# A change to a kernel

A Trainium2 kernel in Tile. Each change is traced through the code before it is run; then its result is given, and at the end why.

## The inputs

The reference program's inputs, by name, type and shape:

~~~text
x: float32 [8, 256, 256]
ctx_768: float32 [8, 256, 192]
L0_attn_W_qkvb: float32 [256, 3088]
L0_attn_W_o: float32 [1024, 256]
L0_attn_ln_g: float32 [256]
L0_attn_ln_b: float32 [256]
L0_xattn_Wq: float32 [256, 1024]
L0_xattn_Wk: float32 [192, 1024]
L0_xattn_Wv: float32 [192, 1024]
L0_xattn_Wout: float32 [1024, 256]
L0_xattn_bout: float32 [256]
L0_ffn_router_w: float32 [256, 8]
L0_ffn_w1: float32 [8, 256, 1024]
L0_ffn_w2: float32 [8, 1024, 256]
~~~

## The kernel

This version passes the check below. Parts that the changes do not touch are left out, as marked.

~~~python
from contextlib import ExitStack
import concourse.bass as bass
import concourse.tile as tile
from concourse import mybir
from concourse.masks import make_identity
from concourse._compat import with_exitstack
F32 = mybir.dt.float32
F32R = mybir.dt.float32r
I32 = mybir.dt.int32
AF = mybir.ActivationFunctionType
ALU = mybir.AluOpType
AX = mybir.AxisListType
PSUM = bass.MemoryType.PSUM
DRAM = bass.MemoryType.DRAM
P = 128
EPS = 1e-5
D_BUFS = 3
KV_AT = 9
MIX_AT = 1.5
FIN_AT = 1.5
EXPAND = 2
T_LAG = 3
A_LAG = 4
O_LAG = 6
P_BUFS = 3
PE_EVERY = 1000
@with_exitstack
def decoder_layer(
    ctx: ExitStack,
    tc: tile.TileContext,
    x: bass.AP,
    ctx_768: bass.AP,
    w_qkvb: bass.AP,
    w_o: bass.AP,
    ln_g: bass.AP,
# ... lines 36 to 45 left out
):
    nc = tc.nc
    T, S, D = x.shape
    GR = S // P
    GT = T * P
    NT = T * S
    DC = D // P
    H, HD = 16, 64
    HE = w_qkvb.shape[1] // H
    HH = H // 4
    HW = HH * HD
    XH, XD = 8, 128
    CC = 96
    E, _, F = w1.shape
    FC = F // P
    CAP = NT // E
    G = NT // P
    NJ = NT // P
    J = P // T
    NI = P // J
    const = ctx.enter_context(tc.tile_pool(name="const", bufs=1))
    ident = const.tile([P, P], F32, name="ident")
    make_identity(nc, ident)
    minus = const.tile([P, P], F32R, name="minus")
    nc.vector.tensor_scalar(minus, ident, -1.0, None, ALU.mult)
    eps = const.tile([P, 1], F32, name="eps")
    nc.gpsimd.memset(eps, EPS)
    same = const.tile([P, J], F32, name="same")
    nc.gpsimd.memset(same, 0.0)
    for k in range(T):
        nc.gpsimd.affine_select(
            out=same, in_=same, compare_op=ALU.not_equal, fill=1.0,
            base=-J * k, pattern=[[-1, J]], channel_multiplier=1,
        )
    dram = ctx.enter_context(tc.tile_pool(name="dram", bufs=1, space=DRAM))
    RW = 2 * D + 2
    slots = dram.tile([E * CAP, RW], F32, name="slots")
    qd = dram.tile([XH, P, 2, NT], F32, name="qd")
    kd = dram.tile([XH, P, 2, 2, 4, 256], F32, name="kd")
    vd = dram.tile([XH, NJ, 2, P, XD], F32, name="vd")
    md = dram.tile([4 * GR, T, P, HH * T], F32, name="md")
    res = ctx.enter_context(tc.tile_pool(name="res", bufs=1))
    xr = res.tile([P, G, D], F32, name="xr")
    small = ctx.enter_context(tc.tile_pool(name="small", bufs=4))
    rw = res.tile([P, DC, E], F32, name="rw")
    mv3 = res.tile([P, G, 2], F32, name="mv3")
    scores = res.tile([P, G, E], F32, name="scores")
    token = res.tile([P, G], I32, name="token")
    nc.gpsimd.iota(token, pattern=[[P, G]], base=0, channel_multiplier=1)
    spare = res.tile([P, G], F32, name="spare")
    nc.vector.tensor_scalar(spare, token, float(E * CAP), None, ALU.add)
    enum_i = res.tile([P, G, E], I32, name="enum_i")
    nc.gpsimd.iota(enum_i, pattern=[[0, G], [1, E]], base=-E, channel_multiplier=0)
    enum = res.tile([P, G, E], F32, name="enum")
    nc.vector.tensor_copy(enum, enum_i)
    before = const.tile([P, 2, P], F32, name="before")
    nc.gpsimd.memset(before, 1.0)
    nc.gpsimd.affine_select(
        out=before[:, 0, :], in_=before[:, 0, :], compare_op=ALU.is_gt, fill=0.0,
        base=0, pattern=[[1, P]], channel_multiplier=-1,
    )
    def statistics(src, n):
        mv = small.tile([P, n, 2], F32, tag="mv", name="mv")
        for i in range(n):
            st = small.tile([P, 6], F32, tag="st", name="st")
            nc.vector.bn_stats(st, src[:, i, :])
            nc.vector.bn_aggr(mv[:, i, :], st)
        inverse_root(mv)
        return mv
    def inverse_root(mv):
        n = mv.shape[1]
        sd = small.tile([P, n], F32, tag="sd", name="sd")
        nc.scalar.activation(sd, mv[:, :, 1], AF.Sqrt, bias=eps)
        nc.vector.reciprocal(mv[:, :, 1], sd)
    def normalise(dst, src, mv, i):
        nc.vector.tensor_scalar(dst, src, mv[:, i, 0:1], mv[:, i, 1:2], ALU.subtract, ALU.mult)
    def split(hi, lo, src, scale=None):
        if scale is None:
            nc.scalar.copy(hi, src)
            nc.vector.tensor_tensor(lo, src, hi, ALU.subtract)
        else:
            nc.scalar.mul(hi, src, scale)
            nc.vector.scalar_tensor_tensor(lo, src, scale, hi, ALU.mult, ALU.subtract)
    def split_product(hi, lo, ps):
        nc.scalar.copy(hi, ps)
        nc.tensor.matmul(ps, minus, hi, start=False, stop=True, skip_group_check=True)
        nc.scalar.copy(lo, ps)
    def product(dst, lhs, rhs, start=True, stop=True):
        n = len(lhs)
        for i, ((ah, al), (bh, bl)) in enumerate(zip(lhs, rhs)):
            nc.tensor.matmul(dst, ah, bh, start=(start and i == 0), stop=False)
            nc.tensor.matmul(dst, ah, bl, start=False, stop=False)
            nc.tensor.matmul(dst, al, bh, start=False, stop=(stop and i == n - 1))
    with ExitStack() as l1:
        b1 = l1.enter_context(tc.tile_pool(name="b1", bufs=1))
        ps_m = l1.enter_context(tc.tile_pool(name="ps_m", bufs=2, space=PSUM))
        ps_t = l1.enter_context(tc.tile_pool(name="ps_t", bufs=1, space=PSUM))
        ps_f = l1.enter_context(tc.tile_pool(name="ps_f", bufs=3, space=PSUM))
        ps_k = l1.enter_context(tc.tile_pool(name="ps_k", bufs=2, space=PSUM))
        for t in range(T):
            (nc.sync, nc.scalar)[t % 2].dma_start(xr[:, t, :], x[t, 0:P, :])
        w_h = w_qkvb.rearrange("(c p) (h e) -> p c h e", p=P, e=HE)
        def load_weights(hh, kinds):
            parts = []
            for name, off, queues in kinds:
                hi = b1.tile([P, DC, HW], F32R, tag=f"w{name}h", name=f"w{name}h")
                lo = b1.tile([P, DC, HW], F32R, tag=f"w{name}l", name=f"w{name}l")
                ws = b1.tile([P, DC, HH, HD], F32, tag=f"ws{name}", name=f"ws{name}")
                for c in range(DC):
                    queues[c].dma_start(ws[:, c], w_h[:, c, hh * HH : (hh + 1) * HH, off : off + HD])
                split(hi, lo, ws.rearrange("p c h d -> p c (h d)"))
                parts.append((hi, lo))
            return parts
        both = (nc.sync, nc.scalar)
        KQ = (("k", HD, both), ("q", 0, both))
        V = (("v", 2 * HD, (nc.sync, nc.sync)),)
        wb_s = b1.tile([P, DC, H], F32, name="wb_s")
        for c in range(DC):
            nc.gpsimd.dma_start(wb_s[:, c, :], w_h[:, c, :, 3 * HD])
        wb = b1.tile([P, DC, 2, H], F32R, name="wb")
        split(wb[:, :, 0, :], wb[:, :, 1, :], wb_s)
        def transposed(dst_h, dst_l, src):
            tp = ps_t.tile([P, 4, P], F32, tag="tp", name="tp")
            for c in range(DC):
                nc.tensor.transpose(tp[:, c, :], src[:, c * P : (c + 1) * P], ident)
            split(dst_h, dst_l, tp[:, 0:DC, :])
        norms = {}
        def first_norm(g):
            mv = b1.tile([P, T, 2], F32, tag="mv1", name="mv1", bufs=2)
            for t in range(T):
                st = small.tile([P, 6], F32, tag="st", name="st")
                nc.vector.bn_stats(st, xr[:, g * T + t, :])
                nc.vector.bn_aggr(mv[:, t, :], st)
            inverse_root(mv)
            hTh = b1.tile([P, DC, GT], F32R, tag="hTh", name="hTh", bufs=2)
            hTl = b1.tile([P, DC, GT], F32R, tag="hTl", name="hTl", bufs=2)
            beta = b1.tile([P, T, H], F32, tag="beta", name="beta", bufs=2)
            norms[g] = (mv, hTh, hTl, beta)
            yield 0.1
            for t in range(T):
                hs = b1.tile([P, D], F32, tag="h", name="h", bufs=2)
                normalise(hs, xr[:, g * T + t, :], mv, t)
                tok = slice(t * P, (t + 1) * P)
                transposed(hTh[:, :, tok], hTl[:, :, tok], hs)
                yield 0.25
            for t in range(T):
                tok = slice(t * P, (t + 1) * P)
                bp = ps_f.tile([P, 512], F32, tag="f", name="bp")
                for c in range(DC):
                    nc.tensor.matmul(
                        bp[:, 0 : 2 * H], hTh[:, c, tok], wb[:, c].rearrange("p a h -> p (a h)"),
                        start=(c == 0), stop=False,
                    )
                for c in range(DC):
                    nc.tensor.matmul(bp[:, 0:H], hTl[:, c, tok], wb[:, c, 0, :], start=False, stop=(c == DC - 1))
                nc.vector.tensor_reduce(
                    beta[:, T - 1 - t, :], bp[:, 0 : 2 * H].rearrange("p (a h) -> p h a", a=2), AX.X, ALU.add
                )
                yield 0.45
            nc.vector.tensor_scalar(beta, beta, -1.0, 87.0, ALU.mult, ALU.min)
            nc.scalar.activation(beta, beta, AF.Exp)
            nc.vector.tensor_scalar(beta, beta, 1.0, None, ALU.add)
            nc.vector.reciprocal(beta, beta)
            yield 0.1
        def keys_values():
            with ExitStack() as kv:
                kp = kv.enter_context(tc.tile_pool(name="kv", bufs=1))
                ctx_rows = ctx_768.rearrange("b s c -> (b s) c").rearrange("(j p) c -> p j c", p=P)
                W4 = 4 * XD
                NH = NJ // 2
                def weights(w, name, hq):
                    hi = kp.tile([CC, 2, W4], F32R, tag=f"{name}h", name=f"{name}h")
                    lo = kp.tile([CC, 2, W4], F32R, tag=f"{name}l", name=f"{name}l")
                    for c in range(2):
                        ws = kp.tile([CC, W4], F32, tag="wst", name="wst")
                        nc.sync.dma_start(ws, w[c * CC : (c + 1) * CC, hq * W4 : (hq + 1) * W4])
                        split(hi[:, c, :], lo[:, c, :], ws)
                    return hi, lo
                for half in range(2):
                    cT = [kp.tile([CC, 2, NH * P], F32R, tag=f"cT{lev}", name=f"cT{lev}") for lev in "hl"]
                    for j in range(0, NH, 4):
                        cs = kp.tile([P, 4, 2 * CC], F32, tag="cs", name="cs")
                        j0 = half * NH + j
                        nc.sync.dma_start(cs, ctx_rows[:, j0 : j0 + 4, :])
                        for c in range(2):
                            tp = ps_k.tile([P, 4, P], F32, tag="f", name="tp")
# ... lines 232 to 240 left out
                    for hq in range(XH // 4):
                        wkh, wkl = weights(wk, "wk", hq)
                        wvh, wvl = weights(wv, "wv", hq)
                        for a in range(4):
                            cols = slice(a * XD, (a + 1) * XD)
                            for b in range(2):
# ... lines 247 to 250 left out
                                ps = ps_k.tile([P, 512], F32, tag="f", name="ps")
# ... lines 252 to 254 left out
                                ev = kp.tile([P, 2, 512], F32R, tag="ev", name="ev", bufs=2)
# ... lines 256 to 261 left out
                        for j in range(NH):
                            keys = slice(j * P, (j + 1) * P)
                            ps = ps_k.tile([P, 512], F32, tag="f", name="ps")
# ... lines 265 to 268 left out
                            ev = kp.tile([P, 2, 512], F32R, tag="ev", name="ev", bufs=2)
# ... lines 270 to 276 left out
        def make_steps(c, t, st):
# ... lines 278 to 280 left out
            qt = b1.tile([P, 2, HW], F32, tag="qt", name="qt", bufs=2)
            for dst, (wh, wl), row, first in ((kt, st["w"][0], 2 * T - 2 - t, 1), (qt, st["w"][1], t, 0)):
                ps = ps_m.tile([P, 2, HW], F32, tag="mm", name="mm")
# ... lines 284 to 289 left out
                e = b1.tile([P, 2, HW], F32, tag="e", name="e", bufs=2)
# ... lines 291 to 297 left out
        def dots(t, st):
            for r in (t, t + 1):
                for row, n, other in (
                    (2 * T - 1 - r, r, st["k"][:, T - 1 - r, :]), (r, r + 1, st["q"][:, r - t, :])
                ):
                    for s in range(0, n, 4):
                        m = min(4, n - s)
                        steps = slice(T - s - m, T - s)
                        prod = b1.tile([P, 4, HW], F32, tag="prod", name="prod", bufs=3)
# ... lines 307 to 314 left out
        def solve(c, st):
# ... lines 316 to 319 left out
            w = b1.tile([P, T, HH], F32, tag="w", name="w")
# ... lines 321 to 326 left out
            xs = b1.tile([P, 2 * T, T, HH], F32, tag="xs", name="xs")
            nc.vector.memset(xs, 0.0)
            nc.vector.memset(xs.rearrange("p a b h -> p (a b) h")[:, T * T : 2 * T * T : T + 1, :], 1.0)
            tmp = b1.tile([P, 9 * 4 * HH], F32, tag="tmp", name="tmp")
# ... lines 331 to 340 left out
            mo = b1.tile([P, T, HH, T], F32, tag="mo", name="mo")
            nc.vector.tensor_copy(mo, xs[:, 0:T, ::-1, :].rearrange("p t r h -> p r h t"))
            nc.sync.dma_start(md[c].rearrange("r p x -> p r x"), mo.rearrange("p r h t -> p r (h t)"))
            mc = b1.tile([P, NI, HH * T], F32, tag="mc", name="mc", bufs=2)
# ... lines 345 to 349 left out
        def mix(c, st, ap):
# ... lines 351 to 353 left out
            A = HW // P
            wo = ap.tile([P, A, D], F32, tag="wo", name="wo")
            nc.sync.dma_start(wo, w_o.rearrange("(c p) d -> p c d", p=P)[:, hh * A : (hh + 1) * A, :])
            loT = ap.tile([P, A, GT], F32, tag="loT", name="loT")
            loT_v = loT.rearrange("p a (x i) -> p a x i", i=NI)
            for i in range(0, NI, 2):
                ps = ps_f.tile([P, 2, HW], F32, tag="f", name="ps")
# ... lines 361 to 365 left out
                v = ap.tile([P, 2, HW], F32, tag="v", name="v", bufs=2)
                nc.scalar.copy(v, ps)
                mx = ap.tile([P, 2, HH, P], F32, tag="mx", name="mx", bufs=1)
# ... lines 369 to 376 left out
                op = ps_f.tile([P, 2, A, P], F32, tag="f", name="op")
# ... lines 378 to 388 left out
            if first:
                sums[g] = ap.tile([P, T, D], F32, tag="hs", name="hs")
            for t in range(0, T, 2):
                ps = ps_f.tile([P, 2, D], F32, tag="f", name="ps")
# ... lines 393 to 402 left out
        def finish(g, ap):
            rows = ap.tile([P, 3, D], F32, tag="rows", name="rows")
# ... lines 405 to 418 left out
            hTh = b1.tile([P, DC, GT], F32R, tag="hTh", name="h2Th", bufs=2)
            hTl = b1.tile([P, DC, GT], F32R, tag="hTl", name="h2Tl", bufs=2)
            for t in range(T):
                h2 = b1.tile([P, D], F32, tag="h", name="h2", bufs=2)
# ... lines 423 to 429 left out
            for h in range(XH):
                ws = ap.tile([P, DC, XD], F32, tag="wqs", name="wqs")
                nc.sync.dma_start(ws, wq_v[:, :, h * XD : (h + 1) * XD])
                wh = ap.tile([P, DC, XD], F32R, tag="wqh", name="wqh")
                wl = ap.tile([P, DC, XD], F32R, tag="wql", name="wql")
                split(wh, wl, ws, 1.5 * XD ** -0.5)
                for b in range(GT // 512):
                    cols = slice(b * 512, (b + 1) * 512)
                    ps = ps_k.tile([P, 512], F32, tag="f", name="ps")
# ... lines 439 to 442 left out
                    ev = ap.tile([P, 2, 512], F32R, tag="qv", name="qv", bufs=2)
                    split_product(ev[:, 0, :], ev[:, 1, :], ps)
                    q0 = g * GT + b * 512
                    nc.sync.dma_start(qd[h, :, :, q0 : q0 + 512], ev.bitcast(F32))
                    yield 1.35
        def run(gen):
            for _ in gen:
                pass
        def at(priority, gen):
            here = tc.cur_priority
            tc.cur_priority = priority
            run(gen)
            tc.cur_priority = here
        run(first_norm(0))
        for t in range(T):
            (nc.sync, nc.scalar)[t % 2].dma_start(xr[:, T + t, :], x[t, P : 2 * P, :])
        empty = b1.tile([P, RW], F32, tag="prod", name="empty", bufs=3)
        nc.gpsimd.memset(empty, 0.0)
        nc.gpsimd.memset(empty[:, RW - 1 :].bitcast(I32), NT)
        nc.sync.dma_start(
            slots.rearrange("(p a) w -> p a w", p=P), empty.unsqueeze(1).to_broadcast([P, E * CAP // P, RW])
        )
        nc.sync.dma_start(rw, router_w.rearrange("(c p) e -> p c e", p=P))
        base = tc.cur_priority
        CH = 1000
        ap = l1.enter_context(tc.tile_pool(name="ap", bufs=1))
        at(base + int(KV_AT * CH), keys_values())
        for c in range(len(chunks)):
            tc.cur_priority = base + c * CH
            st = {"w": load_weights(chunks[c][1], KQ) if c == 0 or chunks[c][1] != chunks[c - 1][1] else st["w"]}
            st["k"] = b1.tile([P, T, HW], F32, tag="k", name="k", bufs=2)
            st["z"] = b1.tile([P, 2 * T, HH], F32, tag="z", name="z", bufs=2)
            st["c"] = b1.tile([P, 2 * T, T, HH], F32, tag="cg", name="cg", bufs=2)
            nc.gpsimd.memset(st["c"], 0.0)
            for t in range(0, T, 2):
                make_steps(c, t, st)
# ... lines 479 to 486 left out
    with ExitStack() as l2:
        p2 = l2.enter_context(tc.tile_pool(name="l2", bufs=2))
        ps_s = l2.enter_context(tc.tile_pool(name="ps_s", bufs=3, space=PSUM))
        ps_a = l2.enter_context(tc.tile_pool(name="ps_a", bufs=2, space=PSUM))
        NB = 4
        NQ = 2 * P
        wout_v = wout.rearrange("(h p) d -> p h d", p=P)
        blocks = [(g, h, b) for g in range(GR) for h in range(XH) for b in range(T // 2)]
        NBL = len(blocks)
# ... lines 496 to 498 left out
        def load_keys(g, h):
            ks = []
            for b in range(NB):
                k = p2.tile([P, 2, 512], F32R, tag="k", name="k", bufs=5)
                nc.scalar.dma_start(
                    k.rearrange("p l (f x) -> p l f x", f=2).bitcast(F32), kd[h, :, :, :, b, :]
                )
                ks.append(k)
            heads[(g, h)] = [ks, None, None]
        def load_values(g, h):
            vs = []
            for c in range(NB):
                v = p2.tile([P, 4, 2, XD], F32R, tag="v", name="v", bufs=5)
                nc.scalar.dma_start(
                    v.bitcast(F32), vd[h, 4 * c : 4 * c + 4].rearrange("a l p d -> p a l d")
                )
                vs.append(v)
            ws = p2.tile([P, D], F32, tag="wos", name="wos", bufs=1)
            nc.scalar.dma_start(ws, wout_v[:, h, :])
            wh = p2.tile([P, D], F32R, tag="woh", name="woh", bufs=1)
            wl = p2.tile([P, D], F32R, tag="wol", name="wol", bufs=1)
            nc.gpsimd.tensor_copy(wh, ws)
            nc.gpsimd.tensor_tensor(wl, ws, wh, ALU.subtract)
            heads[(g, h)][1:] = [vs, (wh, wl)]
        def load_queries(g, h, b):
            q = p2.tile([P, 2, 2 * NQ], F32R, tag="q", name="q", bufs=2)
            q0 = g * GT + b * NQ
            nc.scalar.dma_start(q.bitcast(F32), qd[h, :, :, q0 : q0 + 2 * NQ])
            for o in range(2):
                queries[(g, h, b + o)] = q[:, :, o * NQ : (o + 1) * NQ]
        rows = {}
        def logits(u, i):
            blk, o = divmod(u, 2)
            g, h, b = blocks[blk]
            if i == 0:
                rows[u] = ([], small.tile([P, 2], F32, tag="mx", name="mx"))
# ... lines 535 to 537 left out
            if i % 2 == 0:
                sp.append(ps_s.tile([P, 1024], F32, tag="s", name="s"))
# ... lines 540 to 543 left out
        def greatest(u, half):
            sp, mx = rows[u]
            nc.vector.tensor_reduce(mx[:, half : half + 1], sp[half], AX.X, ALU.max)
            if half == 1:
                nm = small.tile([P, 1], F32, tag="nm", name="nm")
                nc.vector.tensor_scalar(nm, mx[:, 0:1], mx[:, 1:2], -1.0, ALU.max, ALU.mult)
                rows[u] = (sp, nm, small.tile([P, 2], F32, tag="sm", name="sm"))
        weights = {}
        def softmax(u, half):
            sp, nm, sm = rows[u]
            blk, o = divmod(u, 2)
            if blk not in weights:
                weights[blk] = p2.tile([P, 2, 2048], F32, tag="pe", name="pe", bufs=P_BUFS)
            pe = weights[blk][:, o, :]
            if on_pe[blk]:
                dst = pe.rearrange("p (j b k) -> p b j k", b=NB, k=32)[:, 2 * half : 2 * half + 2]
                src = sp[half].rearrange("p (b j k) -> p b j k", b=2, k=32)
            else:
                dst, src = pe[:, half * 1024 : (half + 1) * 1024], sp[half]
            nc.scalar.activation(dst, src, AF.Exp, bias=nm, accum_out=sm[:, half : half + 1])
        scales = {}
        def row_sums(u):
            sm = rows.pop(u)[2]
            rs = small.tile([P, 1], F32, tag="rs", name="rs", bufs=16)
            nc.vector.tensor_reduce(rs, sm, AX.X, ALU.add)
            nc.vector.reciprocal(rs, rs)
            scales[u] = rs
        spread = {}
        def shuffle(blk):
            if on_pe[blk]:
                return
            pe = weights.pop(blk).rearrange("p o (b x) -> p o b x", b=NB)
            d = p2.tile([P, 2, NB, 512], F32, tag="d", name="d", bufs=D_BUFS)
            for a in range(NB):
                for b in range(NB):
                    nc.sync.dma_start(d[b * 32 : (b + 1) * 32, :, a, :], pe[a * 32 : (a + 1) * 32, :, b, :])
            spread[blk] = d
        turned = {}
        def turn(blk, c):
            hi = p2.tile([P, 2, NQ], F32R, tag="pTh", name="pTh", bufs=6)
            lo = p2.tile([P, 2, NQ], F32R, tag="pTl", name="pTl", bufs=6)
            if on_pe[blk]:
                pe = weights[blk]
                tp = ps_s.tile([P, 2, NQ], F32, tag="s", name="tp")
# ... lines 588 to 595 left out
            else:
                d = spread[blk].rearrange("p o a (j k) -> p j (o a) k", k=32)
                f = p2.tile([P, 2, NQ], F32, tag="pT", name="pT", bufs=3)
# ... lines 599 to 607 left out
        def attend(blk, c):
            g, h, _ = blocks[blk]
            v = heads[(g, h)][1][c // 2]
            if c == 0:
                att[blk] = ps_a.tile([P, 2, NQ], F32, tag="ap", name="ap")
            hi, lo = turned.pop((blk, c))
            a0 = c % 2 * 2
            product(
                att[blk][:, 0, :], [(v[:, a0 + a, 0, :], v[:, a0 + a, 1, :]) for a in range(2)],
                [(hi[:, a, :], lo[:, a, :]) for a in range(2)], start=(c == 0), stop=(c == 7),
            )
        outs = {}
        def outputs(blk):
            oT = p2.tile([P, 2, NQ], F32R, tag="oT", name="oT")
            split(oT[:, 0, :], oT[:, 1, :], att[blk][:, 0, :])
            outs[blk] = oT
        def project(blk):
            g, h, _ = blocks[blk]
            oT = outs.pop(blk)
            yp = att[blk]
            for o in range(2):
                cols = slice(o * P, (o + 1) * P)
                product(yp[:, o, :], [(oT[:, 0, cols], oT[:, 1, cols])], [heads[(g, h)][2]])
        def add_up(blk):
            g, h, b = blocks[blk]
            yp = att.pop(blk)
            for o in range(2):
                xt = xr[:, g * T + 2 * b + o, :]
                nc.vector.scalar_tensor_tensor(xt, yp[:, o, :], scales.pop(2 * blk + o), xt, ALU.mult, ALU.add)
        def tile_of(n):
            return n % GR * T + n // GR
        def route(tiles):
            lo, hi = tiles[0], tiles[-1] + 1
            for i in tiles:
                st = small.tile([P, 6], F32, tag="st", name="st")
                nc.vector.bn_stats(st, xr[:, i, :])
                nc.vector.bn_aggr(mv3[:, i, :], st)
            inverse_root(mv3[:, lo:hi, :])
            for i in tiles:
                h3 = p2.tile([P, D], F32, tag="h3", name="h3", bufs=2)
                normalise(h3, xr[:, i, :], mv3, i)
                tp = ps_s.tile([P, 1024], F32, tag="s", name="tp")
                for c in range(DC):
                    nc.tensor.transpose(tp[:, c * P : (c + 1) * P], h3[:, c * P : (c + 1) * P], ident)
                hT = p2.tile([P, DC, P], F32, tag="h3T", name="h3T", bufs=1)
                nc.scalar.copy(hT, tp[:, 0 : DC * P].rearrange("p (c t) -> p c t", c=DC))
                for c in range(DC):
                    nc.tensor.matmul(tp[:, 512 : 512 + E], hT[:, c, :], rw[:, c, :], start=(c == 0), stop=(c == DC - 1))
                nc.vector.tensor_copy(scores[:, i % T * GR + i // T, :], tp[:, 512 : 512 + E])
        counted = []
        scatters = []
        def dispatch(n0, n1):
            n = n1 - n0
            per = slice(n0, n1)
            def wide(a):
                return a.unsqueeze(2).to_broadcast([P, n, E])
            def new(name, *shape):
                return p2.tile([P, *shape], F32, tag=name, name=name, bufs=1)
            pr = new("pr", n, E)
            t1 = new("t1", n)
            sc = scores[:, per, :]
            nc.vector.tensor_reduce(t1, sc, AX.X, ALU.max)
            nc.vector.tensor_tensor(pr, sc, wide(t1), ALU.subtract)
            nc.scalar.activation(pr, pr, AF.Exp)
            nc.vector.tensor_reduce(t1, pr, AX.X, ALU.add)
            nc.vector.reciprocal(t1, t1)
            nc.vector.tensor_tensor(pr, pr, wide(t1), ALU.mult)
            gate = new("gate", n)
            nc.vector.tensor_reduce(gate, pr, AX.X, ALU.max)
            nc.vector.tensor_tensor(pr, pr, wide(gate), ALU.is_equal)
            nc.vector.tensor_tensor(pr, pr, enum[:, per, :], ALU.mult)
            first = new("first", n)
            nc.vector.tensor_reduce(first, pr, AX.X, ALU.min)
            oh = new("oh", n, E)
            nc.vector.tensor_tensor(oh, enum[:, per, :], wide(first), ALU.is_equal)
            up = [new(f"up{i}", n + 1, E) for i in range(2)]
            if counted:
                nc.vector.tensor_copy(up[0][:, 0, :], counted[0])
            else:
                nc.vector.memset(up[0][:, 0, :], 0.0)
            nc.vector.tensor_copy(up[0][:, 1:, :], oh)
            d = 1
            while d <= n:
                nc.vector.tensor_copy(up[1][:, 0:d, :], up[0][:, 0:d, :])
                nc.vector.tensor_tensor(up[1][:, d:, :], up[0][:, d:, :], up[0][:, : n + 1 - d, :], ALU.add)
                up = up[::-1]
                d *= 2
            if n1 < G:
                last = new("last", E)
                nc.vector.tensor_copy(last, up[0][:, n, :])
                counted.append(last)
            cnt = ps_s.tile([P, 1024], F32, tag="s", name="cnt")[:, 0 : n * E].rearrange("p (n e) -> p n e", e=E)
            nc.tensor.matmul(cnt, before[:, 0, :], oh, start=True, stop=False)
            nc.tensor.matmul(cnt, before[:, 1, :], up[0][:, 0:n, :], start=False, stop=True)
            nc.vector.tensor_tensor(pr, cnt, oh, ALU.mult)
            at = new("at", n)
            nc.vector.tensor_reduce(at, pr, AX.X, ALU.add)
            over = new("over", n)
            nc.vector.tensor_scalar(over, at, float(CAP), None, ALU.is_ge)
            nc.vector.tensor_scalar(first, first, float(CAP), float(E * CAP), ALU.mult, ALU.add)
            nc.vector.tensor_tensor(at, at, first, ALU.add)
            nc.vector.tensor_tensor(t1, spare[:, per], at, ALU.subtract)
            nc.vector.tensor_tensor(t1, t1, over, ALU.mult)
            nc.vector.tensor_tensor(at, at, t1, ALU.add)
            put = p2.tile([P, n], I32, tag="put", name="put", bufs=1)
            nc.vector.tensor_copy(put, at)
            for k in range(0, n, 7):
                m = min(7, n - k)
                row = p2.tile([P, m, RW], F32, tag="pe", name="row", bufs=P_BUFS)
                for o in range(m):
                    i = tile_of(n0 + k + o)
                    normalise(row[:, o, 0:D], xr[:, i, :], mv3, i)
                    nc.scalar.copy(row[:, o, D : 2 * D], xr[:, i, :])
                nc.vector.tensor_copy(row[:, :, RW - 2], gate[:, k : k + m])
                nc.vector.tensor_copy(row[:, :, RW - 1].bitcast(I32), token[:, n0 + k : n0 + k + m])
                for o in range(m):
                    scatters.append(nc.gpsimd.indirect_dma_start(
                        out=slots,
                        out_offset=bass.IndirectOffsetOnAxis(ap=put[:, k + o : k + o + 1], axis=0),
                        in_=row[:, o, :],
                        in_offset=None,
                        bounds_check=E * CAP - 1,
                        oob_is_err=False,
                    ))
        seq = list(range(NBL))
        for i in range(1, NBL):
            if on_pe[i]:
                seq[i - 1], seq[i] = seq[i], seq[i - 1]
        N = 2 * NBL
# ... lines 737 to 739 left out
        def stage(u, lag):
            i, o = divmod(u - lag, 2)
            return (seq[i], o) if 0 <= i < NBL else (None, o)
        for u in range(N + O_LAG + 1):
            tb, to = stage(u, T_LAG)
            ab, ao = stage(u, A_LAG)
            ob, oo = stage(u, O_LAG)
            for i in range(4):
                if u < N:
                    logits(u, i)
                if tb is not None:
                    turn(tb, 4 * to + i)
                if u < N and i % 2 == 1:
                    greatest(u, i // 2)
                if 1 <= u <= N and i % 2 == 0:
                    softmax(u - 1, i // 2)
                if ab is not None:
                    attend(ab, 4 * ao + i)
            if 1 <= u <= N:
                row_sums(u - 1)
            if u >= 2 and u % 2 == 0 and u // 2 - 1 < NBL:
                shuffle(u // 2 - 1)
            if ob is not None and oo == 0:
                outputs(ob)
                project(ob)
                add_up(ob)
                g, h, b = blocks[ob]
                if h == XH - 1 and g == 0 and b == T // 2 - 1:
                    route(range(0, T))
                if h == XH - 1 and g == 1 and b == T // 2 - 2:
                    route(range(T, 2 * T - 2))
                if h == XH - 1 and g == 1 and b == T // 2 - 1:
                    route(range(2 * T - 2, 2 * T))
            nb = (u + 1) // 2
            if u % 2 == 1 and nb < NBL:
                if blocks[nb] not in queries:
                    load_queries(*blocks[nb])
                if blocks[nb][0:2] not in heads:
                    load_keys(*blocks[nb][0:2])
            i = (u - A_LAG) // 2 + 1
            if 0 <= i < NBL and heads[blocks[seq[i]][0:2]][1] is None:
                load_values(*blocks[seq[i]][0:2])
        dispatch(0, G - 4)
        dispatch(G - 4, G)
        for g in range(GR):
            nc.sync.dma_start(
                out[:, g * P : (g + 1) * P, :].rearrange("t p d -> p t d"), xr[:, g * T : (g + 1) * T, :]
            )
    with ExitStack() as l3:
        wp = l3.enter_context(tc.tile_pool(name="l3w", bufs=2))
        p3 = l3.enter_context(tc.tile_pool(name="l3", bufs=2))
        ps_t = l3.enter_context(tc.tile_pool(name="ps_t3", bufs=2, space=PSUM))
        ps_h = l3.enter_context(tc.tile_pool(name="ps_h", bufs=2, space=PSUM))
        ps_o = l3.enter_context(tc.tile_pool(name="ps_o", bufs=2, space=PSUM))
        def load_expert(e):
            a = wp.tile([P, DC, F], F32, tag="w1", name="w1_s")
            nc.sync.dma_start(a, w1[e].rearrange("(c p) f -> p c f", p=P))
            b = wp.tile([P, FC, D], F32, tag="w2", name="w2_s")
            nc.sync.dma_start(b, w2[e].rearrange("(c p) d -> p c d", p=P))
            return a, b
        def split_expert(a, b):
            ah = wp.tile([P, DC, F], F32R, tag="w1h", name="w1h")
            al = wp.tile([P, DC, F], F32R, tag="w1l", name="w1l")
            bh = wp.tile([P, FC, D], F32R, tag="w2h", name="w2h")
            bl = wp.tile([P, FC, D], F32R, tag="w2l", name="w2l")
            for hi, lo, src in ((ah, al, a), (bh, bl, b)):
                nc.vector.tensor_copy(hi, src)
                nc.gpsimd.tensor_tensor(lo, src, hi, ALU.subtract)
            return ah, al, bh, bl
        raw = load_expert(0)
        ready = [split_expert(*raw)]
        raw = load_expert(1)
        CT = CAP // P
        for e in range(E):
            w1h, w1l, w2h, w2l = ready.pop(0)
            if e + 1 < E:
                ready.append(split_expert(*raw))
            if e + 2 < E:
                raw = load_expert(e + 2)
            xe = p3.tile([P, CT, RW], F32, tag="xe", name="xe")
            nc.scalar.dma_start(xe, slots[e * CAP : (e + 1) * CAP, :].rearrange("(a p) w -> p a w", p=P))
            tp = ps_t.tile([P, DC, CT, P], F32, tag="tp", name="tp")
            for c in range(DC):
                for a in range(CT):
                    nc.tensor.transpose(tp[:, c, a, :], xe[:, a, c * P : (c + 1) * P], ident)
            xT = [p3.tile([P, DC, CAP], F32R, tag=f"xT{lev}", name=f"xT{lev}") for lev in "hl"]
            split(xT[0], xT[1], tp.rearrange("p c a t -> p c (a t)"))
            ge = []
            for f in range(0, FC, 2):
                hp = ps_h.tile([P, 2, CAP], F32, tag="hp", name="hp")
# ... lines 830 to 835 left out
                gs = p3.tile([P, 2, CAP], F32, tag="gs", name="gs", bufs=4)
                nc.scalar.activation(gs, hp, AF.Gelu_apprx_tanh)
                gh = p3.tile([P, 2, CAP], F32R, tag="gh", name="gh", bufs=8)
                gl = p3.tile([P, 2, CAP], F32R, tag="gl", name="gl", bufs=8)
                nc.vector.tensor_copy(gh, gs)
                nc.vector.tensor_tensor(gl, gs, gh, ALU.subtract)
                ge += [(gh[:, o, :], gl[:, o, :]) for o in range(2)]
            for a in range(CT):
                cols = slice(a * P, (a + 1) * P)
                op = ps_o.tile([P, 512], F32, tag="op", name="op")
# ... lines 846 to 849 left out
                y = p3.tile([P, D], F32, tag="y", name="y", bufs=4)
                nc.vector.scalar_tensor_tensor(
                    y, op[:, 0:D], xe[:, a, RW - 2 : RW - 1], xe[:, a, D : 2 * D], ALU.mult, ALU.add
                )
                nc.gpsimd.indirect_dma_start(
                    out=out.rearrange("t s d -> (t s) d"),
                    out_offset=bass.IndirectOffsetOnAxis(ap=xe[:, a, RW - 1 : RW].bitcast(I32), axis=0),
                    in_=y,
                    in_offset=None,
                    bounds_check=NT - 1,
                    oob_is_err=False,
                )
_INS = [
# ... lines 863 to 866 left out
_OUTS = [((8, 256, 256), "float32")]
def kernel(**inputs):
# ... lines 869 to 875 left out
    for name in _INS:
        a = _np.ascontiguousarray(inputs[name])
        arrays[f"in_{name}_dram"] = a
        args.append(nc.dram_tensor(f"in_{name}_dram", a.shape, _mybir.dt.from_np(a.dtype), kind="ExternalInput").ap())
    for i, (shape, dtype) in enumerate(_OUTS):
        dt = _mybir.dt.from_np(_np.dtype(dtype))
        args.append(nc.dram_tensor(f"out_{i}_dram", shape, dt, kind="ExternalOutput").ap())
# ... lines 883 to 888 left out
~~~

## The check

Each version is built for the chip and then run in the instruction-level simulator with its race detector on. The run must end, and the outputs must be finite and agree with the reference within bounds. A version can fail by a data race, a semaphore race, a deadlock, NaN or inf, wrong values, a read of memory that it has not written, or a refusal by the build. The simulator fills memory that was never written with NaN and refuses most reads of bytes that still belong to an earlier tile. Tile gives a tile its slot at its first write; tiles of one tag take their slots in the order in which the code first writes them, while other ready work may be reordered; a deadlock over slots is found when the kernel is built.

## Change 1, to the kernel above

~~~diff
--- before.py
+++ after.py
@@ -15,6 +15,8 @@
 P = 128
 EPS = 1e-5
 D_BUFS = 3
+ROUTE_N = 1
+XE_BUFS = 4
 KV_AT = 9
 MIX_AT = 1.5
 FIN_AT = 1.5
@@ -66,8 +68,6 @@
     const = ctx.enter_context(tc.tile_pool(name="const", bufs=1))
     ident = const.tile([P, P], F32, name="ident")
     make_identity(nc, ident)
-    minus = const.tile([P, P], F32R, name="minus")
-    nc.vector.tensor_scalar(minus, ident, -1.0, None, ALU.mult)
     eps = const.tile([P, 1], F32, name="eps")
     nc.gpsimd.memset(eps, EPS)
     same = const.tile([P, J], F32, name="same")
@@ -78,8 +78,7 @@
             base=-J * k, pattern=[[-1, J]], channel_multiplier=1,
         )
     dram = ctx.enter_context(tc.tile_pool(name="dram", bufs=1, space=DRAM))
-    RW = 2 * D + 2
-    slots = dram.tile([E * CAP, RW], F32, name="slots")
+    table = dram.tile([NT + 1, 2 * D], F32, name="table")
     qd = dram.tile([XH, P, 2, NT], F32, name="qd")
     kd = dram.tile([XH, P, 2, 2, 4, 256], F32, name="kd")
     vd = dram.tile([XH, NJ, 2, P, XD], F32, name="vd")
@@ -92,12 +91,14 @@
     scores = res.tile([P, G, E], F32, name="scores")
     token = res.tile([P, G], I32, name="token")
     nc.gpsimd.iota(token, pattern=[[P, G]], base=0, channel_multiplier=1)
-    spare = res.tile([P, G], F32, name="spare")
-    nc.vector.tensor_scalar(spare, token, float(E * CAP), None, ALU.add)
-    enum_i = res.tile([P, G, E], I32, name="enum_i")
-    nc.gpsimd.iota(enum_i, pattern=[[0, G], [1, E]], base=-E, channel_multiplier=0)
+    after = res.tile([P, G], F32, name="after")
+    nc.vector.tensor_scalar(after, token, -float(NT), None, ALU.add)
+    rank = const.tile([P, P], F32, name="rank")
+    CT = CAP // P
+    NS = E * CT
+    taken = res.tile([P, NS], I32, name="taken")
+    gates = res.tile([P, 2, NS], F32, name="gates")
     enum = res.tile([P, G, E], F32, name="enum")
-    nc.vector.tensor_copy(enum, enum_i)
     before = const.tile([P, 2, P], F32, name="before")
     nc.gpsimd.memset(before, 1.0)
     nc.gpsimd.affine_select(
@@ -144,6 +145,14 @@
         ps_k = l1.enter_context(tc.tile_pool(name="ps_k", bufs=2, space=PSUM))
         for t in range(T):
             (nc.sync, nc.scalar)[t % 2].dma_start(xr[:, t, :], x[t, 0:P, :])
+        minus = b1.tile([P, P], F32R, name="minus")
+        nc.vector.tensor_scalar(minus, ident, -1.0, None, ALU.mult)
+        number = b1.tile([P, P], I32, name="number")
+        nc.gpsimd.iota(number, pattern=[[1, P]], base=0, channel_multiplier=0)
+        nc.vector.tensor_copy(rank, number)
+        number = b1.tile([P, G, E], I32, name="number2")
+        nc.gpsimd.iota(number, pattern=[[0, G], [1, E]], base=-E, channel_multiplier=0)
+        nc.vector.tensor_copy(enum, number)
         w_h = w_qkvb.rearrange("(c p) (h e) -> p c h e", p=P, e=HE)
         def load_weights(hh, kinds):
             parts = []
@@ -456,12 +465,9 @@
         run(first_norm(0))
         for t in range(T):
             (nc.sync, nc.scalar)[t % 2].dma_start(xr[:, T + t, :], x[t, P : 2 * P, :])
-        empty = b1.tile([P, RW], F32, tag="prod", name="empty", bufs=3)
+        empty = b1.tile([1, 2 * D], F32, tag="prod", name="empty", bufs=3)
         nc.gpsimd.memset(empty, 0.0)
-        nc.gpsimd.memset(empty[:, RW - 1 :].bitcast(I32), NT)
-        nc.sync.dma_start(
-            slots.rearrange("(p a) w -> p a w", p=P), empty.unsqueeze(1).to_broadcast([P, E * CAP // P, RW])
-        )
+        nc.sync.dma_start(table[NT : NT + 1, :], empty)
         nc.sync.dma_start(rw, router_w.rearrange("(c p) e -> p c e", p=P))
         base = tc.cur_priority
         CH = 1000
@@ -634,28 +640,30 @@
             for o in range(2):
                 xt = xr[:, g * T + 2 * b + o, :]
                 nc.vector.scalar_tensor_tensor(xt, yp[:, o, :], scales.pop(2 * blk + o), xt, ALU.mult, ALU.add)
-        def tile_of(n):
-            return n % GR * T + n // GR
-        def route(tiles):
-            lo, hi = tiles[0], tiles[-1] + 1
+        def norm_rows(tiles):
             for i in tiles:
                 st = small.tile([P, 6], F32, tag="st", name="st")
                 nc.vector.bn_stats(st, xr[:, i, :])
                 nc.vector.bn_aggr(mv3[:, i, :], st)
-            inverse_root(mv3[:, lo:hi, :])
-            for i in tiles:
-                h3 = p2.tile([P, D], F32, tag="h3", name="h3", bufs=2)
-                normalise(h3, xr[:, i, :], mv3, i)
-                tp = ps_s.tile([P, 1024], F32, tag="s", name="tp")
-                for c in range(DC):
-                    nc.tensor.transpose(tp[:, c * P : (c + 1) * P], h3[:, c * P : (c + 1) * P], ident)
-                hT = p2.tile([P, DC, P], F32, tag="h3T", name="h3T", bufs=1)
-                nc.scalar.copy(hT, tp[:, 0 : DC * P].rearrange("p (c t) -> p c t", c=DC))
-                for c in range(DC):
-                    nc.tensor.matmul(tp[:, 512 : 512 + E], hT[:, c, :], rw[:, c, :], start=(c == 0), stop=(c == DC - 1))
-                nc.vector.tensor_copy(scores[:, i % T * GR + i // T, :], tp[:, 512 : 512 + E])
+        rows_of = table[0:NT, :].rearrange("(t g p) w -> p g t w", p=P, g=GR)
+        def route(i):
+            g, t = divmod(i, T)
+            h3 = p2.tile([P, D], F32, tag="h3", name="h3", bufs=2)
+            normalise(h3, xr[:, i, :], mv3, i)
+            nc.sync.dma_start(rows_of[:, g, t, 0:D], h3)
+            tp = ps_s.tile([P, 1024], F32, tag="s", name="tp")
+            for c in range(DC):
+                nc.tensor.transpose(tp[:, c * P : (c + 1) * P], h3[:, c * P : (c + 1) * P], ident)
+            hT = p2.tile([P, DC, P], F32, tag="h3T", name="h3T", bufs=1)
+            nc.scalar.copy(hT, tp[:, 0 : DC * P].rearrange("p (c t) -> p c t", c=DC))
+            for c in range(DC):
+                nc.tensor.matmul(tp[:, 512 : 512 + E], hT[:, c, :], rw[:, c, :], start=(c == 0), stop=(c == DC - 1))
+            nc.vector.tensor_copy(scores[:, t * GR + g, :], tp[:, 512 : 512 + E])
+        def keep_rows(g):
+            xg = xr[:, g * T : (g + 1) * T, :]
+            nc.sync.dma_start(rows_of[:, g, :, D : 2 * D], xg)
+            nc.sync.dma_start(out[:, g * P : (g + 1) * P, :].rearrange("t p d -> p t d"), xg)
         counted = []
-        scatters = []
         def dispatch(n0, n1):
             n = n1 - n0
             per = slice(n0, n1)
@@ -676,10 +684,9 @@
             nc.vector.tensor_reduce(gate, pr, AX.X, ALU.max)
             nc.vector.tensor_tensor(pr, pr, wide(gate), ALU.is_equal)
             nc.vector.tensor_tensor(pr, pr, enum[:, per, :], ALU.mult)
-            first = new("first", n)
-            nc.vector.tensor_reduce(first, pr, AX.X, ALU.min)
+            nc.vector.tensor_reduce(t1, pr, AX.X, ALU.min)
             oh = new("oh", n, E)
-            nc.vector.tensor_tensor(oh, enum[:, per, :], wide(first), ALU.is_equal)
+            nc.vector.tensor_tensor(oh, enum[:, per, :], wide(t1), ALU.is_equal)
             up = [new(f"up{i}", n + 1, E) for i in range(2)]
             if counted:
                 nc.vector.tensor_copy(up[0][:, 0, :], counted[0])
@@ -696,39 +703,45 @@
                 last = new("last", E)
                 nc.vector.tensor_copy(last, up[0][:, n, :])
                 counted.append(last)
-            cnt = ps_s.tile([P, 1024], F32, tag="s", name="cnt")[:, 0 : n * E].rearrange("p (n e) -> p n e", e=E)
+            ps = ps_s.tile([P, 1024], F32, tag="s", name="cnt")
+            cnt = ps[:, 0 : n * E].rearrange("p (n e) -> p n e", e=E)
             nc.tensor.matmul(cnt, before[:, 0, :], oh, start=True, stop=False)
             nc.tensor.matmul(cnt, before[:, 1, :], up[0][:, 0:n, :], start=False, stop=True)
             nc.vector.tensor_tensor(pr, cnt, oh, ALU.mult)
-            at = new("at", n)
-            nc.vector.tensor_reduce(at, pr, AX.X, ALU.add)
-            over = new("over", n)
-            nc.vector.tensor_scalar(over, at, float(CAP), None, ALU.is_ge)
-            nc.vector.tensor_scalar(first, first, float(CAP), float(E * CAP), ALU.mult, ALU.add)
-            nc.vector.tensor_tensor(at, at, first, ALU.add)
-            nc.vector.tensor_tensor(t1, spare[:, per], at, ALU.subtract)
-            nc.vector.tensor_tensor(t1, t1, over, ALU.mult)
-            nc.vector.tensor_tensor(at, at, t1, ALU.add)
-            put = p2.tile([P, n], I32, tag="put", name="put", bufs=1)
-            nc.vector.tensor_copy(put, at)
-            for k in range(0, n, 7):
-                m = min(7, n - k)
-                row = p2.tile([P, m, RW], F32, tag="pe", name="row", bufs=P_BUFS)
-                for o in range(m):
-                    i = tile_of(n0 + k + o)
-                    normalise(row[:, o, 0:D], xr[:, i, :], mv3, i)
-                    nc.scalar.copy(row[:, o, D : 2 * D], xr[:, i, :])
-                nc.vector.tensor_copy(row[:, :, RW - 2], gate[:, k : k + m])
-                nc.vector.tensor_copy(row[:, :, RW - 1].bitcast(I32), token[:, n0 + k : n0 + k + m])
-                for o in range(m):
-                    scatters.append(nc.gpsimd.indirect_dma_start(
-                        out=slots,
-                        out_offset=bass.IndirectOffsetOnAxis(ap=put[:, k + o : k + o + 1], axis=0),
-                        in_=row[:, o, :],
-                        in_offset=None,
-                        bounds_check=E * CAP - 1,
-                        oob_is_err=False,
-                    ))
+            pos = new("pos", n)
+            nc.vector.tensor_reduce(pos, pr, AX.X, ALU.add)
+            half = new("half", n, CT)
+            nc.vector.tensor_scalar(half[:, :, 0], pos, float(P), None, ALU.is_lt)
+            nc.vector.tensor_scalar(t1, pos, float(P), None, ALU.is_ge)
+            nc.vector.scalar_tensor_tensor(half[:, :, 1], pos, float(CAP), t1, ALU.is_lt, ALU.mult)
+            nc.vector.scalar_tensor_tensor(pos, t1, -float(P), pos, ALU.mult, ALU.add)
+            place = p2.tile([P, n, P], F32, tag="pe", name="place", bufs=P_BUFS)
+            nc.vector.tensor_tensor(
+                place, rank.unsqueeze(1).to_broadcast([P, n, P]), pos.unsqueeze(2).to_broadcast([P, n, P]),
+                ALU.is_equal,
+            )
+            sel = p2.tile([P, n, 2, E, CT], F32, tag="pT", name="sel", bufs=3)
+            nc.vector.tensor_tensor(
+                sel[:, :, 0], oh.unsqueeze(3).to_broadcast([P, n, E, CT]),
+                half.unsqueeze(2).to_broadcast([P, n, E, CT]), ALU.mult,
+            )
+            sel_v = sel.rearrange("p n a e c -> p n a (e c)")
+            for a, val in ((1, gate), (0, after[:, per])):
+                nc.vector.tensor_tensor(
+                    sel_v[:, :, a], sel_v[:, :, 0], val.unsqueeze(2).to_broadcast([P, n, NS]), ALU.mult
+                )
+            slot = ps[:, 512 : 512 + 2 * NS]
+            for i in range(n):
+                nc.tensor.matmul(
+                    slot, place[:, i, :], sel_v[:, i].rearrange("p a s -> p (a s)"), start=(i == 0), stop=(i == n - 1)
+                )
+            flat = gates.rearrange("p a s -> p (a s)")
+            if n0 == 0:
+                nc.vector.tensor_copy(flat, slot)
+            else:
+                nc.vector.tensor_tensor(flat, flat, slot, ALU.add)
+            if n1 == G:
+                nc.vector.tensor_scalar(taken, gates[:, 0, :], float(NT), None, ALU.add)
         seq = list(range(NBL))
         for i in range(1, NBL):
             if on_pe[i]:
@@ -740,6 +753,7 @@
         def stage(u, lag):
             i, o = divmod(u - lag, 2)
             return (seq[i], o) if 0 <= i < NBL else (None, o)
+        todo = []
         for u in range(N + O_LAG + 1):
             tb, to = stage(u, T_LAG)
             ab, ao = stage(u, A_LAG)
@@ -764,12 +778,18 @@
                 project(ob)
                 add_up(ob)
                 g, h, b = blocks[ob]
-                if h == XH - 1 and g == 0 and b == T // 2 - 1:
-                    route(range(0, T))
-                if h == XH - 1 and g == 1 and b == T // 2 - 2:
-                    route(range(T, 2 * T - 2))
-                if h == XH - 1 and g == 1 and b == T // 2 - 1:
-                    route(range(2 * T - 2, 2 * T))
+                if h == XH - 1:
+                    norm_rows(range(g * T + 2 * b, g * T + 2 * b + 2))
+                    n = {(0, 3): T, (1, 2): T - 2, (1, 3): 2}.get((g, b), 0)
+                    if n:
+                        i1 = g * T + 2 * b + 2
+                        inverse_root(mv3[:, i1 - n : i1, :])
+                        todo += range(i1 - n, i1)
+                    if b == T // 2 - 1:
+                        keep_rows(g)
+            for _ in range(ROUTE_N):
+                if todo:
+                    route(todo.pop(0))
             nb = (u + 1) // 2
             if u % 2 == 1 and nb < NBL:
                 if blocks[nb] not in queries:
@@ -780,11 +800,9 @@
             if 0 <= i < NBL and heads[blocks[seq[i]][0:2]][1] is None:
                 load_values(*blocks[seq[i]][0:2])
         dispatch(0, G - 4)
+        while todo:
+            route(todo.pop(0))
         dispatch(G - 4, G)
-        for g in range(GR):
-            nc.sync.dma_start(
-                out[:, g * P : (g + 1) * P, :].rearrange("t p d -> p t d"), xr[:, g * T : (g + 1) * T, :]
-            )
     with ExitStack() as l3:
         wp = l3.enter_context(tc.tile_pool(name="l3w", bufs=2))
         p3 = l3.enter_context(tc.tile_pool(name="l3", bufs=2))
@@ -802,22 +820,27 @@
             al = wp.tile([P, DC, F], F32R, tag="w1l", name="w1l")
             bh = wp.tile([P, FC, D], F32R, tag="w2h", name="w2h")
             bl = wp.tile([P, FC, D], F32R, tag="w2l", name="w2l")
-            for hi, lo, src in ((ah, al, a), (bh, bl, b)):
-                nc.vector.tensor_copy(hi, src)
-                nc.gpsimd.tensor_tensor(lo, src, hi, ALU.subtract)
+            nc.scalar.copy(ah, a)
+            nc.gpsimd.tensor_tensor(al, a, ah, ALU.subtract)
+            nc.scalar.copy(bh, b)
+            nc.vector.tensor_tensor(bl, b, bh, ALU.subtract)
             return ah, al, bh, bl
         raw = load_expert(0)
         ready = [split_expert(*raw)]
         raw = load_expert(1)
-        CT = CAP // P
         for e in range(E):
             w1h, w1l, w2h, w2l = ready.pop(0)
             if e + 1 < E:
                 ready.append(split_expert(*raw))
             if e + 2 < E:
                 raw = load_expert(e + 2)
-            xe = p3.tile([P, CT, RW], F32, tag="xe", name="xe")
-            nc.scalar.dma_start(xe, slots[e * CAP : (e + 1) * CAP, :].rearrange("(a p) w -> p a w", p=P))
+            xe = p3.tile([P, CT, 2 * D], F32, tag="xe", name="xe", bufs=XE_BUFS)
+            for a in range(CT):
+                s = e * CT + a
+                nc.gpsimd.indirect_dma_start(
+                    out=xe[:, a, :], out_offset=None, in_=table,
+                    in_offset=bass.IndirectOffsetOnAxis(ap=taken[:, s : s + 1], axis=0),
+                )
             tp = ps_t.tile([P, DC, CT, P], F32, tag="tp", name="tp")
             for c in range(DC):
                 for a in range(CT):
@@ -847,13 +870,14 @@
                     op[:, 0:D], [(gh[:, cols], gl[:, cols]) for gh, gl in ge],
                     [(w2h[:, f, :], w2l[:, f, :]) for f in range(FC)],
                 )
+                s = e * CT + a
                 y = p3.tile([P, D], F32, tag="y", name="y", bufs=4)
                 nc.vector.scalar_tensor_tensor(
-                    y, op[:, 0:D], xe[:, a, RW - 2 : RW - 1], xe[:, a, D : 2 * D], ALU.mult, ALU.add
+                    y, op[:, 0:D], gates[:, 1, s : s + 1], xe[:, a, D : 2 * D], ALU.mult, ALU.add
                 )
                 nc.gpsimd.indirect_dma_start(
                     out=out.rearrange("t s d -> (t s) d"),
-                    out_offset=bass.IndirectOffsetOnAxis(ap=xe[:, a, RW - 1 : RW].bitcast(I32), axis=0),
+                    out_offset=bass.IndirectOffsetOnAxis(ap=taken[:, s : s + 1], axis=0),
                     in_=y,
                     in_offset=None,
                     bounds_check=NT - 1,
~~~

### Trace

1. Hunks, in order.
   - Constants `ROUTE_N = 1` and `XE_BUFS = 4` are added.
   - `minus` moves from `const` to `b1`, and `spare` and `enum_i` go. `after`, `rank`, `taken`, `gates` are new, and `enum` and `rank` are filled from `number` tiles in `b1`.
   - DRAM `slots` becomes `table` [NT+1, 2D]; only row NT is preset, from `empty` (tag "prod").
   - `route` becomes one tile per call, fed by `todo`. `norm_rows` and `keep_rows` are split off; `h3` and `xr` go to `table` and `xr` to `out`.
   - `dispatch` replaces the scatters by one-hot matmuls into `ps[:, 512:544]` (tag "s"), with `place` on tag "pe" and `sel` on tag "pT".
   - A `while todo` drain is placed between the two dispatches.
   - In `split_expert`, ScalarE now makes `hi`. `xe` is gathered from `table` by `taken`, and the gate comes from `gates`.

2. Sizes. `_OUTS` gives T=8, S=256, D=256, so GR=2, NT=2048, G=16, DC=2. `half[:, :, 1]` and `half` of width CT agree with CT=2, hence CAP=256, E=8, NS=16. NBL = 2·8·4 = 64 and N = 128.

3. Is there space in l2?
   - Tags in bytes: pe 49152, d 49152, k 20480, v 20480, wos/woh/wol 3072, q 8192, pTh/pTl 24576, pT 6144, oT 4096, h3 2048, h3T 1024; together 188416.
   - Dispatch tiles add about 1920, and const, res and small about 21472. That is about 211808 of about 212,800.
   - The former total was about 416 bytes larger. `place` needs 12·512 = 6144 inside 16384, and `sel` 1536 inside 2048. It fits.
   - The l1 total depends partly on omitted lines; the growth there is about 1 KiB. In l3 `xe` grows by about 8 KiB, well below the limit for F around 1024.

4. Does `minus` in `b1` outlive its readers? `split_product` is its printed reader, called in the l1 functions. Parts of `turn` are left out, so nothing more can be said there.

5. Slot arithmetic.
   - `pos` is the rank within the expert. For pos=130, t1=1, half = (0, 1), and pos becomes 2; `place` matches column 2.
   - For pos=300, half = (0, 0), so nothing is placed.
   - `sel` first holds oh·half, then a=1 takes gate times it, then a=0 is scaled in place by token−2048. The order `((1, gate), (0, after[:, per]))` keeps the mask until last.
   - Column s = e·CT+c matches `s = e * CT + a`. An empty slot sums to 0, so `taken` = 2048, the zero row, and the store drops it through `bounds_check=NT - 1`.
   - Operands are SBUF fp32 and only one input is in PSUM. The values are sound provided that the scores are.

6. PSUM banks. `ps` spans two 2 KiB banks: `cnt` uses columns 0..95 (first bank) and `slot` 512..543 (second). The `start` of the `slot` group clears written bits only over its own bank, as the Trainium skill's PSUM page states for the zero region. `cnt` is untouched.

7. Could the extra "s" tile per iteration deadlock? The order is sp(u,0), sp(u,1), route tile, sp(u+1,0), with three slots. The route tile is released by its own copies, whose inputs come from earlier `add_up` work; sp(u-1) is released by softmax independently. No cycle appears.

8. Are the `table` reads covered? Columns 0:D come from `h3` in `route`, D:2D from `keep_rows`, and row NT from `empty`. Each row is written once all 16 routes have run, which the drain ensures before l3. The gather uses tile `table`, so Tile's tracking orders it. `out` is written by `keep_rows` and then by the scatter, as the earlier pair of writes was, with Tile ordering them.

9. Does every score column exist before the dispatch that reads it? `dispatch(0, G - 4)` covers n = 0..11 and reads `sc = scores[:, per, :]`. The writer is `scores[:, t * GR + g, :]` in `route(i)`. Columns 0..11 are t = 0..5 for both g, that is, tiles 0..5 and 8..13.
   - First batch: block 31 = (0,7,3) comes out where u−6 = 62, so u = 68. `todo` gets tiles 0..7, routed at u = 68..75. All are done early.
   - Second batch: block 62 = (1,7,2) gives u−6 = 124, u = 130. i1 = 8+4+2 = 14 and n = 6, so `todo` = 8..13.
   - Third batch: block 63 at u = 132 appends 14 and 15.

10. The last trips by hand, with `for u in range(N + O_LAG + 1)`, which is range(135), so the last u is 134.
    - u=130: route(8).
    - u=131: route(9).
    - u=132: todo = 10..15, route(10).
    - u=133: route(11).
    - u=134: route(12).
    
    The loop ends with `todo` = [13, 14, 15]. Next comes `dispatch(0, G - 4)`, and only after it `while todo: route(todo.pop(0))`.

11. Which column does tile 13 fill? divmod(13, 8) = (1, 5), column 5·2+1 = 11, which lies inside 0..11. The first reader is `nc.vector.tensor_reduce(t1, sc, AX.X, ALU.max)`, whose input includes column 11.
    
    Can another write have filled it? The only printed writer of `scores` is `route`, and the removed version called `route(range(T, 2 * T - 2))` in full at block 62, covering tiles 8..13 before any dispatch. That guarantee disappeared with `ROUTE_N`.
    
    Could Tile's ordering save it? Dependencies follow code order: the write of column 11 comes after the read, so it is a write-after-read and must wait for it. The read therefore precedes the write on every schedule. `scores` sits in `res`, allocated first and never recycled, so those bytes are unwritten and hold the NaN fill.

12. Could hidden lines change the count? Lines 496–498 and 737–739 are left out. N, O_LAG, blocks and range are printed, and nothing printed alters them. If a pair were swapped at the end, the count of routes after the six are queued would still have to rise by one; `PE_EVERY = 1000` against 64 blocks does not suggest that.

13. What follows from the read? NaN in column 11 makes `gate`, `pr` and `sel` NaN there. The matmul sums over all i, so the NaN spreads through `gates` and `taken`. The symptom would be NaN, but its origin is the unwritten read.

14. Remaining places. `split_expert` has ScalarE copying SBUF to SBUF, then GpSimd and VectorE subtracting from SBUF; these are legal. The gather's index `taken[:, s : s + 1]` is I32, written in the second dispatch. `norm_rows` writes mv3 before `inverse_root` over the same range: at block 62 the range is 8..13, covered by b = 0, 1, 2.

15. Weighing. The one certain fault is step 11: five routes fit after the six tiles are queued, so score column 11 is read by the first dispatch before anything writes it, on every schedule. The forecast is failure as a read of never-written memory; the same fault could be reported as NaN instead.

Verdict before the run: it reads memory that it has not written, or goes out of bounds (chance of passing: 5 in 100).

### Result

The version read memory that it had not written, or went out of bounds.

~~~text
RuntimeError: Attempt to read data for sbuf tensor scores_107 (id: 12) accessed memory that's partially uninitialized
~~~

## Trying a fix

Step 11 found this fault: the uninitialised `scores_107` in the message is `scores`, whose column 11 waits for tile 13 while `dispatch(0, G - 4)` reads it. The repair must route every queued tile up to 13 first; tiles 14 and 15 can stay between the dispatches.

~~~diff
--- before.py
+++ after.py
@@ -800,4 +800,6 @@
             if 0 <= i < NBL and heads[blocks[seq[i]][0:2]][1] is None:
                 load_values(*blocks[seq[i]][0:2])
+        while len(todo) > 2:
+            route(todo.pop(0))
         dispatch(0, G - 4)
         while todo:
~~~

After the loop `todo` holds 13, 14 and 15, so the new line routes exactly tile 13 and fills column 11. Columns 0 to 11 are then complete, and 13 and 15 are filled by the old drain. `mv3` for tile 13 is ready since block 62, and no tile or tag is added. The remaining risk is a fault in the gather, the one-hot sums or the rounding of `taken` that the early stop hid. Chance of passing: 86 in 100.

The patched version passed the check.

The run confirms that tile 13 was the only missing route and that tiles 14 and 15 may stay between the dispatches; it was not run on a chip. The patch cures the fault and gives up nothing of the change: the first dispatch needs tile 13's scores anyway. The literal 2 fits `G - 4` and the two tiles of the third batch, so a change to any of them calls for a new check that the first dispatch finds its columns written.

## Why change 1 failed

Tile orders accesses by the order in which the code makes them, so a read called before its only write gets no wait that could help it; this rests on that order and on the message. Before the change, one call at block 62 routed the whole batch. By the same order, a chip would route the 128 tokens of tile 13 by whatever bytes column 11 held (inferred, not run).

The trace in hindsight. The forecast was right, for the right cause. Steps 10 and 11 decided it, and both recount correctly.

Step 13 is false where it says "the NaN spreads through `gates` and `taken`". `oh` comes from `ALU.is_equal`, so `sel_v[:, :, 0]` holds finite values, and `after` is finite. Only the half multiplied by `gate` could carry NaN, so `taken`, made from `gates[:, 0, :]`, would stay finite. The same step's claim that `pr` is NaN holds only until `ALU.is_equal` overwrites it, and its claim that `sel` is NaN holds at most for the `gate` half. The run stopped at the read, so this did not matter.

Step 4 rested on left-out lines, step 3 guessed "F around 1024", and step 12 leaned on `on_pe` lines not printed. The pass of the patched version fits the findings of steps 3, 5, 6, 7 and 8 on space, slot arithmetic, PSUM banks, deadlock and the `table` reads.

To carry over. When work done in one batch is spread over loop trips through a queue, count the trips left after the last push, and check that each reader placed after the loop comes behind the drain of the entries it needs.
